# A change to a kernel

A Trainium2 kernel in raw Bass. Each change is traced through the code before it is run; then its result is given, and at the end why.

## The inputs

From the reference program:

~~~python
kernel_name = 'mk_hybrid_d1_jaxref_r8_a1f707'
~~~

The reference program's inputs, by name, type and shape:

~~~text
L0_attn_a_x: float32 [8, 512, 128]
L0_attn_a_Wq: float32 [128, 128]
L0_attn_a_Wk: float32 [128, 128]
L0_attn_a_Wv: float32 [128, 128]
L0_attn_a_g_scale: float32 []
L0_attn_b_Wq: float32 [128, 1024]
L0_attn_b_Wk: float32 [128, 1024]
L0_attn_b_Wv: float32 [128, 1024]
L0_attn_b_Wo: float32 [1024, 128]
L0_attn_b_rel_bias_table: float32 [32, 16]
L0_ffn_w_router: float32 [128, 8]
L0_ffn_w1: float32 [8, 128, 512]
L0_ffn_b1: float32 [8, 512]
L0_ffn_w2: float32 [8, 512, 128]
L0_ffn_b2: float32 [8, 128]
~~~

## The kernel

This version passes the check below. Parts that the changes do not touch are left out, as marked.

~~~python
import math
from contextlib import ExitStack
import numpy as np
import concourse.bass as bass
from concourse import mybir
F32 = mybir.dt.float32
F32R = mybir.dt.float32r
BF16 = mybir.dt.bfloat16
I32 = mybir.dt.int32
ALU = mybir.AluOpType
ACT = mybir.ActivationFunctionType
AX = mybir.AxisListType
P = 128
B, S, D = 8, 512, 128
TB = S // P
NT = B * TB
N_TOK = B * S
HEADS = 16
DA = D // HEADS
# ... lines 20 to 22 left out
GROUPS = HEADS // 4
HID = 512
HC = HID // P
E_N, TOPK = 8, 2
CAP = int(1.5 * 4 * 256 * TOPK / E_N)
CT = CAP // P
N_SLOT = E_N * CAP
ROW = D + 2
# ... lines 31 to 33 left out
BUCKETS = 32
REL = 1024
WREL = S + (TB - 1) * P
COPIES = 16
# ... lines 38 to 40 left out
    def __init__(self, sem, per, primed=True):
        self.sem, self.per, self.base = sem, per, self.BASE if primed else 0
# ... lines 43 to 46 left out
def prime(eng):
    while Signal.made:
        eng.sem_inc(Signal.made.pop().sem, Signal.BASE)
def wait(eng, signal, b, k):
    eng.wait_ge(signal.sem, signal.at(b, k))
class Chain:
    def __init__(self, eng, sem):
        self.eng, self.sem, self.n = eng, sem, 0
# ... lines 55 to 57 left out
    def hold(self):
        self.eng.wait_ge(self.sem, self.n)
# ... lines 60 to 64 left out
        self.step = Signal(sem(f"ln_step_{tag}"), 2 * TB)
# ... lines 66 to 69 left out
    return dict(stats=sb(f"ln_stats_{tag}", [P, TB, 6]), moments=sb(f"ln_moments_{tag}", [P, TB, 2]),
                var=sb(f"ln_vareps_{tag}", [P, TB]), rstd=sb(f"ln_r_{tag}", [P, TB]))
# ... lines 72 to 75 left out
class Router:
# ... lines 77 to 84 left out
    def __init__(self, nc, g, sb, sem, f, x, held, xT, bufs=1):
# ... lines 86 to 92 left out
        self.rows = [own(f"rows{n}", [P, TOPK, TB, ROW]) for n in range(bufs)]
        self.xT = xT
# ... lines 95 to 99 left out
        self.before = own("before", [P, TB + 1, E_N])
# ... lines 101 to 106 left out
        self.step = Signal(sem(f"r_step{f}"), self.SLOTS)
        self.pow_done = Signal(sem(f"r_pow{f}"), 1)
        self.turn_ps, self.logit_ps, self.count_ps = [Signal(sem(f"r_{n}{f}"), 1) for n in ("turn", "logits", "counts")]
        self.ex_ready = Signal(sem(f"r_ex{f}"), 1)
        self.copied = Signal(sem(f"r_copied{f}"), 1)
        self.scattered = Signal(sem(f"r_scattered{f}"), 16 * TOPK * TB, primed=False)
# ... lines 113 to 133 left out
    def norm_moments(self, dve, b):
        V = self.nc.vector
        wait(dve, self.step, b, self.STATS)
        dve.sem_inc(self.g["passed"], 1)
# ... lines 138 to 149 left out
    def copy_turned(self, dve, b, turned):
        wait(dve, self.turn_ps, b, 1)
        self.nc.vector.tensor_copy(self.xT[:, :], turned).then_inc(self.step.sem, 1)
# ... lines 153 to 158 left out
    def pick(self, dve, b, k):
        V, step = self.nc.vector, self.step
        values, at = ((self.ex, self.FIRST), (self.ex2, self.SECOND))[k]
        if k == 0:
            wait(dve, self.ex_ready, b, 1)
        V.tensor_reduce(self.m[:, k, :], values[:, :, :], AX.X, ALU.max).then_inc(step.sem, 1)
        wait(dve, step, b, at)
        V.tensor_tensor(self.eq[:, :, :], values[:, :, :], self.per_tile(self.m[:, k, :]), ALU.is_equal).then_inc(step.sem, 1)
        wait(dve, step, b, at + 1)
        V.tensor_tensor(self.rank[:, :, :], self.eq[:, :, :], self.per_expert(self.rev[:, :]), ALU.mult).then_inc(step.sem, 1)
        wait(dve, step, b, at + 2)
        V.tensor_reduce(self.wm[:, :], self.rank[:, :, :], AX.X, ALU.max).then_inc(step.sem, 1)
        wait(dve, step, b, at + 3)
        V.tensor_tensor(self.oh[:, k, :, :], self.per_expert(self.rev[:, :]), self.per_tile(self.wm[:, :]),
                        ALU.is_equal).then_inc(step.sem, 1)
        wait(dve, step, b, at + 4)
        if k == 0:
            V.scalar_tensor_tensor(out=self.ex2[:, :, :], in0=self.oh[:, 0, :, :], scalar=-2.0, in1=self.ex[:, :, :],
                                   op0=ALU.mult, op1=ALU.add).then_inc(step.sem, 1)
            wait(dve, step, b, at + 5)
    def run_counts(self, dve, b):
        V, step = self.nc.vector, self.step
# ... lines 181 to 185 left out
    def select(self, dve, b):
        for k in range(TOPK):
            self.pick(dve, b, k)
        self.run_counts(dve, b)
    def weigh(self, dve, b):
        V, step = self.nc.vector, self.step
# ... lines 192 to 195 left out
        V.tensor_tensor(self.rows[b % self.bufs][:, :, :, D], self.m[:, :, :], self.rtot[:, :].unsqueeze(1).to_broadcast([P, TOPK, TB]),
                        ALU.mult).then_inc(step.sem, 1)
        V.tensor_copy(self.rows[b % self.bufs][:, :, :, D + 1].bitcast(I32),
                      self.token_no[:, bass.ds(b * TB, TB), 0].unsqueeze(1).to_broadcast([P, TOPK, TB])).then_inc(step.sem, 1)
    def take_counts(self, dve, b, counts):
        V, step = self.nc.vector, self.step
        wait(dve, self.count_ps, b, 1)
        V.tensor_scalar(self.over[:, :, :], counts, float(CAP), float(2 * N_SLOT), ALU.is_ge, ALU.mult).then_inc(step.sem, 1)
        V.tensor_tensor(self.place[:, :, :], counts, self.per_expert(self.base[:, :]), ALU.add).then_inc(step.sem, 1)
    def address(self, dve, b):
        V, step = self.nc.vector, self.step
# ... lines 207 to 209 left out
        V.tensor_tensor(self.prod[:, :, :, :], self.oh[:, :, :, :],
                        self.place[:, :, :].unsqueeze(1).to_broadcast([P, TOPK, TB, E_N]), ALU.mult).then_inc(step.sem, 1)
# ... lines 212 to 215 left out
    def locate(self, dve, b, counts):
        self.weigh(dve, b)
        self.take_counts(dve, b, counts)
        self.address(dve, b)
    def turn(self, pe, b, turned, free):
        wait(pe, self.step, b, self.ROWS)
        free()
        for i in range(TB):
            last = self.nc.tensor.transpose(turned[:, i * P:(i + 1) * P], self.rows[b % self.bufs][:, 0, i, 0:D], self.g["ident"][:, :])
        last.then_inc(self.turn_ps.sem, 1)
    def logits(self, pe, b, out, free):
# ... lines 227 to 229 left out
        for i in range(TB):
            last = self.nc.tensor.matmul(out[:, i * E_N:(i + 1) * E_N], self.xT[:, i * P:(i + 1) * P], self.w[:, :],
                                         start=True, stop=True)
        last.then_inc(self.logit_ps.sem, 1)
    def counts(self, pe, b, out, free):
# ... lines 235 to 240 left out
    def exps(self, act, b):
        wait(act, self.step, b, self.SHIFTED)
        self.nc.scalar.activation(self.ex[:, :, :], self.shifted[:, :, :], ACT.Exp).then_inc(self.ex_ready.sem, 1)
# ... lines 244 to 247 left out
    def copy_rows(self, pool, b):
        wait(pool, self.step, b, self.ROWS)
        pool.sem_inc(self.g["passed_pool"], 1)
        self.nc.gpsimd.tensor_copy(self.rows[b % self.bufs][:, 1, :, 0:D], self.rows[b % self.bufs][:, 0, :, 0:D]).then_inc(self.copied.sem, 1)
    def scatter(self, pool, b, pieces=range(TOPK * TB)):
        wait(pool, self.copied, b, 1)
        wait(pool, self.step, b, self.SLOTS)
        pool.sem_inc(self.g["passed_pool"], 1)
        for piece in pieces:
            k, t = piece // TB, piece % TB
            self.nc.gpsimd.indirect_dma_start(
                self.g["slots"][self.f], bass.IndirectOffsetOnAxis(ap=self.slot[b % self.bufs][:, k, t:t + 1], axis=0),
                self.rows[b % self.bufs][:, k, t, :], None, bounds_check=N_SLOT - 1, oob_is_err=False).then_inc(self.scattered.sem, 16)
# ... lines 261 to 294 stand in the diff
        inv_sum = sb("inv_sum", [P, TB, 4])
        o_norm = sb("o_norm", [P, TB, 4, DA])
        zeros = sb("zeros", [P, TB * D])
        gs = sb("gs", [P, 1])
        gneg = sb("gneg", [P, 1])
        gbound = sb("gbound", [P, 1])
        score_ps = [ps(f"score_ps{n}", 2 * S) for n in range(2)]
        aux_ps = ps("aux_ps", 2 * S)
        o_ps = ps("o_ps", S)
        t_ps = ps("t_ps", S)
        w_in, w_ps, w_ready = sem("wa_in"), sem("wa_ps"), sem("wa_ready")
# ... lines 306 to 312 stand in the diff
        xT_ps = Signal(sem("xT_ps_a"), 1)
        xT_ready = Signal(sem("xT_ready_a"), 1)
        qk_ps = Signal(sem("qk_ps"), 1)
        v_ps = Signal(sem("v_ps"), 1)
        sq_ready = Signal(sem("sq_ready"), 1)
        v_staged = Signal(sem("v_staged"), 1)
        v_ready = Signal(sem("v_ready"), GROUPS)
# ... lines 320 to 325 left out
        stacks_in = [Signal(sem(f"stacks_in{i}"), 16 * 2) for i in range(GROUPS)]
        NCH = 32
        AT_PE, SQUARE_AT = [3, 5, 7, 17], 9
        ROUTE_MORE = dict(turn=23, logits=25, exps=28, counts=31)
        ROUTE_LAST = dict(turn=13, logits=15, exps=18, counts=25)
        s_ready = Signal(sem("s_ready"), NCH)
        p_ready = Signal(sem("p_ready"), NCH)
# ... lines 333 to 338 left out
        def store_rows(sp, b):
            wait(sp, res_done, b, GROUPS)
            sp.sem_inc(g["passed_sp"], 1)
            sp.dma_start(g["x_mid"].rearrange("(b t p) d -> b p t d", b=B, p=P)[bass.ds(b, 1), :, :, :].rearrange("o p t d -> (o p) t d"),
                         x_res[:, bass.ds(b * TB, TB), :]).then_inc(x_stored, 16)
        @block.sync
        def _(sp):
            x_all = g["x"].rearrange("b (t p) d -> p (b t) d", p=P)
            sp.dma_start(x_res[:, 0:TB, :], x_all[:, 0:TB, :]).then_inc(x_first, 16)
            for n, name in enumerate(("a_Wq", "a_Wk", "a_Wv")):
                sp.dma_start(w_raw[:, n, :], g[name]).then_inc(w_in, 16)
            sp.dma_start(gs[:, :], g["g_scale"].to_broadcast([P, 1])).then_inc(gs_in, 16)
            prime(sp)
            sp.dma_start(table[:, :], g["rel_table"]).then_inc(table_in, 16)
            sp.dma_start(onehot[:, :], g["onehot"]).then_inc(table_in, 16)
            sp.dma_start(x_res[:, TB:NT, :], x_all[:, TB:NT, :]).then_inc(x_rest, 16)
            sp.dma_start(g["e_b1"][:, :, :], g["b1"].rearrange("e (c p) -> p e c", p=P),
                         allow_slow_non_contiguous=True).then_inc(e_in, 16)
            sp.dma_start(g["e_b2"][:, :, :], g["b2"].rearrange("e d -> (e d)").unsqueeze(0).to_broadcast([P, E_N * D])
                         .rearrange("p (e d) -> p e d", d=D)).then_inc(e_in, 16)
            def parts_to_dram(b):
                for own, ready in enumerate((hi_ready, rest_ready)):
                    wait(sp, ready, b, 1)
                    sp.sem_inc(g["passed_sp"], 1)
                    for other in range(2):
                        sp.dma_start(q_dram[:, other, own].rearrange("h d t -> h d t"), parts[:, own, 0, :].bitcast(F32)).then_inc(parts_out.sem, 16)
                        if b >= 1:
                            sp.dma_start(k_dram[:, own, other].rearrange("h d t -> h d t"), parts[:, own, 1, :].bitcast(F32)).then_inc(parts_out.sem, 16)
                wait(sp, parts_out, b, 16 * 8)
                sp.sem_inc(g["passed_sp"], 1)
            def stacks(b):
                if b >= 2:
                    wait(sp, s_ready, b - 2, NCH)
                    sp.sem_inc(g["passed_sp"], 1)
                for grp in range(GROUPS):
                    for stack, dram in ((k_stack, k_dram), (q_stack, q_dram)):
                        sp.dma_start(stack[b % 2][:, grp, :].bitcast(F32),
                                     dram[4 * grp:4 * grp + 4].rearrange("h m n d t -> (h m n d) t")).then_inc(stacks_in[grp].sem, 16)
            def spread_bias():
# ... lines 378 to 390 stand in the diff
                    sp.sem_inc(g["passed_sp"], 1)
                if before:
                    store_rows(sp, b - 1)
                if b == 0:
                    spread_bias()
# ... lines 396 to 402 left out
            for n in range(B):
                blank(0, n, slots_clear)
            clear_y()
            batch(1, True)
            for n in range(B):
                blank(1, n, cleared)
# ... lines 409 to 411 left out
        @block.gpsimd
        def _(pool):
# ... lines 414 to 424 left out
            ch.link(nc.gpsimd.memset(blank_rows[:, :, :], 0.0))
            nc.gpsimd.iota(blank_rows[:, :, ROW - 1:ROW].bitcast(I32), pattern=[[0, CT], [0, 1]],
# ... lines 427 to 430 left out
            nc.gpsimd.memset(v_ext[:, :, :, DA:DA + 1], 1.0).then_inc(clear_a, 1)
            pool.wait_ge(clear_a, 2)
            def move_v(grp):
                heads = slice(4 * grp, 4 * grp + 4)
                nc.gpsimd.tensor_copy(v_ext[:, :, heads, 0:DA], v_stage[:, :, heads, :]).then_inc(v_ready.sem, 1)
# ... lines 436 to 439 left out
            def batch(b, before):
# ... lines 441 to 443 left out
                for grp in range(GROUPS):
                    wait(pool, av_done, b, 2 * grp + 2)
                    pool.sem_inc(g["passed_pool"], 1)
# ... lines 447 to 456 left out
            for grp in range(GROUPS):
                move_v(grp)
            inverse_std(TB, NT, 2)
# ... lines 460 to 463 left out
            def scatter_after(b, groups_done, part):
                wait(pool, av_done, B - 1, groups_done)
                pool.sem_inc(g["passed_pool"], 1)
# ... lines 467 to 484 left out
        def _(act):
            act.wait_ge(w_ps, 1)
            nc.scalar.activation(w3[:, :], t_ps[:, 0:3 * D], ACT.Copy).then_inc(w_ready, 1)
            act.wait_ge(gs_step, 2)
            def square(b):
                wait(act, qk_ps, b, 1)
                nc.scalar.activation(squares[:, :], aux_ps[:, :], ACT.Square).then_inc(sq_ready.sem, 1)
            def attend(b, before, more):
                at = ROUTE_MORE if more else ROUTE_LAST
                for c in range(NCH):
                    q = c // 4
                    wait(act, s_ready, b, c + 1)
# ... lines 497 to 502 left out
                    nc.scalar.activation(probs[q % 2][:, c % 4 // 2, pair:pair + 2, :].rearrange("p h t -> p (h t)"), score_ps[c % 2][:, :], ACT.Exp,
                                         bias=gbound[:, :]).then_inc(p_ready.sem, 1)
# ... lines 505 to 508 left out
            def bias_table():
                act.wait_ge(table_ps, 1)
                for q in range(2):
                    nc.scalar.activation(bias_rows[:, q * S:(q + 1) * S], score_ps[1][0:HEADS, q * S:(q + 1) * S],
                                         ACT.Copy, scale=-1.0).then_inc(table_sb, 1)
            def first_k_parts():
                for own, ready in enumerate((hi_ready, rest_ready)):
                    wait(act, ready, 0, 1)
                    act.sem_inc(g["passed_act"], 1)
                    for other in range(2):
                        act.dma_start(k_dram[:, own, other].rearrange("h d t -> h d t"), parts[:, own, 1, :].bitcast(F32)).then_inc(parts_out.sem, 16)
# ... lines 520 to 528 left out
        def _(dve):
# ... lines 530 to 534 left out
            def prepare(b, stage):
# ... lines 536 to 543 left out
                elif stage == 1:
                    wait(dve, xT_ps, b, 1)
                    nc.vector.tensor_copy(xT[:, :], aux_ps[:, 0:S]).then_inc(xT_ready.sem, 1)
                elif stage == 2:
                    wait(dve, v_ps, b, 1)
                    wait(dve, v_ready, 0, b * GROUPS)
                    nc.vector.tensor_copy(v_stage[:, :, :, :],
                                          (t_ps[:, :] if b == 0 else aux_ps[:, S:2 * S]).rearrange("p (t h d) -> p t h d", t=TB, h=HEADS)).then_inc(v_staged.sem, 1)
# ... lines 552 to 577 left out
                else:
                    wait(dve, qkT_ps, b, 1)
                    wait(dve, parts_out, 0, b * parts_out.per)
                    nc.vector.tensor_copy(parts[:, 0, :, :].rearrange("p n t -> p (n t)"), aux_ps[:, :]).then_inc(hi_ready.sem, 1)
# ... lines 582 to 585 left out
            def statistics(lo, hi, n):
                for t in range(lo, hi):
                    nc.vector.bn_stats(stats[:, t, :], x_res[:, t, :]).then_inc(ln_step, 1)
# ... lines 589 to 593 left out
            def take(b, grp):
                wait(dve, av_done, b, 2 * grp + 2)
                nc.vector.tensor_copy(o_sb[:, :], o_ps[:, :]).then_inc(o_copied.sem, 1)
            def finish(b, grp):
                wait(dve, oT_ps, b, grp + 1)
                o_t = t_ps[:, :].rearrange("p (t h w) -> p t h w", t=TB, h=4)
                nc.vector.reciprocal(inv_sum[:, :, :], o_t[:, :, :, DA]).then_inc(on_step.sem, 1)
# ... lines 601 to 609 left out
            counts = aux_ps[:, S + TB * E_N:S + 2 * TB * E_N].rearrange("p (t e) -> p t e", e=E_N)
            def batch(b, before):
# ... lines 612 to 615 left out
                if before:
                    finish(b - 1, 3)
                    wait(dve, res_done, b - 1, GROUPS)
# ... lines 619 to 639 left out
            def last_batch(b):
                take(b - 1, 3)
                finish(b - 1, 3)
                wait(dve, res_done, b - 1, GROUPS)
# ... lines 644 to 672 left out
            wait(dve, res_done, B - 1, GROUPS)
# ... lines 674 to 681 left out
        def _(pe):
# ... lines 683 to 688 left out
            def prepare(b, stage):
# ... lines 690 to 713 left out
                else:
                    wait(pe, unit_ready, b, 1)
                    for n in range(2):
                        for i in range(TB):
                            last = nc.tensor.transpose(aux_ps[:, n * S + i * P:n * S + (i + 1) * P],
                                                       qk_unit[:, i, n * D:(n + 1) * D], g["ident"][:, :])
                    last.then_inc(qkT_ps.sem, 1)
            def scores(b, c, before):
# ... lines 722 to 727 left out
                elif c == 1:
                    pe.wait_ge(table_sb, 2)
                for n in range(2):
                    r = 32 * (2 * (c % 2) + n)
                    last = nc.tensor.matmul(score_ps[c % 2][:, n * S:(n + 1) * S],
                                            k_stack[b % 2][r:r + 32, grp, kt * P:(kt + 1) * P],
                                            q_stack[b % 2][r:r + 32, grp, :], start=True, stop=True)
                last.then_inc(s_ready.sem, 1)
# ... lines 736 to 750 left out
            def to_tokens(b, grp):
# ... lines 752 to 754 left out
                else:
                    wait(pe, on_step, 0, b * 2 * GROUPS)
# ... lines 757 to 761 left out
            counts = aux_ps[:, S + TB * E_N:S + 2 * TB * E_N]
            def attend(b, before, more):
                at = ROUTE_MORE if more else ROUTE_LAST
                for q in range(8):
                    if before and q == 1:
                        to_tokens(b - 1, GROUPS - 1)
                    if q >= 3 and q % 2 == 1:
                        to_tokens(b, (q - 3) // 2)
                    for part in range(4):
# ... lines 771 to 783 left out
                        if before and c == at["counts"]:
                            r.counts(pe, b - 1, counts, lambda: None)
            def bias_table():
                pe.wait_ge(table_in, 32)
                for q in range(2):
                    last = nc.tensor.matmul(score_ps[1][0:HEADS, q * S:(q + 1) * S], table[:, :],
                                            onehot[:, q * S:(q + 1) * S], start=True, stop=True)
# ... lines 791 to 793 left out
            bias_table()
            prepare(0, 3)
            attend(0, False, True)
            for b in range(1, B - 1):
                attend(b, True, True)
            attend(B - 1, True, False)
            for n in range(2):
                values(B - 1, 7, n)
            to_tokens(B - 1, GROUPS - 1)
# ... lines 803 to 820 stand in the diff
        def sb(name, shape, dt=F32):
            return ctx.enter_context(nc.sbuf_tensor(f"{name}_f{f}", shape, dt))
        def ps(name, cols):
            return ctx.enter_context(nc.psum_tensor(f"{name}_f{f}", [P, cols], F32))
        two = range(2)
        w1, w2 = weights or (sb("w1", [D, E_N, HID]), sb("w2", [P, E_N, HC, D]))
        loaded = [sem(f"e_loaded{f}_{e}") for e in range(E_N)]
        rows = sb("rows", [P, E_N, CT, ROW])
        rT = [sb(f"rT{n}", [D, CAP]) for n in two]
        hT = [sb(f"hT{n}", [P, HC, CAP]) for n in two]
        o_b = [sb(f"o_b{n}", [P, CT, D]) for n in two]
        o_g = sb("o_g", [P, E_N, CT, D])
# ... lines 833 to 842 left out
        @block.sync
        def _(sp):
            if f == 1:
                before["bias_read"](sp)
            for e in range(E_N):
                sp.dma_start(w1[:, e, :], g["w1"][e]).then_inc(loaded[e], 16)
                sp.dma_start(w2[:, e, :, :], g["w2"][e].rearrange("(c p) d -> p c d", p=P)).then_inc(loaded[e], 16)
            before["rows"](sp)
# ... lines 851 to 864 stand in the diff
                pe.wait_ge(loaded[e], there)
                if e >= 1:
                    pe.wait_ge(rT_ready, e)
                for c in range(CT):
                    last = nc.tensor.transpose(T_ps[:, c * P:(c + 1) * P], rows[:, e, c, 0:D], g["ident"][:, :])
# ... lines 870 to 879 left out
            for e in range(E_N):
# ... lines 881 to 885 left out
                for c in range(CT):
# ... lines 887 to 892 left out
        @block.scalar
        def _(act):
            for e in range(E_N):
# ... lines 896 to 901 left out
                for m in range(HC):
                    act.wait_ge(h_ps, e * HC + m + 1)
                    nc.scalar.activation(hT[e % 2][:, m, :], H_ps[m][:, 0:CAP], ACT.Relu,
                                         bias=b1[:, e, m:m + 1]).then_inc(h_ready, 1)
        @block.vector
        def _(dve):
            for e in range(E_N):
# ... lines 909 to 911 left out
                nc.vector.tensor_tensor(o_b[e % 2][:, :, :], O_ps[e % 2][:, 0:CT * D].rearrange("p (c d) -> p c d", d=D),
                                        b2[:, e, :].unsqueeze(1).to_broadcast([P, CT, D]), ALU.add).then_inc(ob_ready, 1)
                dve.wait_ge(loaded[e], there)
                dve.wait_ge(ob_ready, e + 1)
                nc.vector.tensor_tensor(o_g[:, e, :, :], o_b[e % 2][:, :, :],
                                        rows[:, e, :, D:D + 1].to_broadcast([P, CT, D]), ALU.mult).then_inc(og_ready, 1)
        @block.gpsimd
        def _(pool):
            for e in range(E_N):
                pool.wait_ge(og_ready, e + 1)
                if e >= ways:
                    pool.wait_ge(sent[e % ways], 16 * CT * (e // ways))
                for c in range(CT):
                    nc.gpsimd.indirect_dma_start(targets[e % ways], bass.IndirectOffsetOnAxis(ap=rows[:, e, c, ROW - 1:ROW].bitcast(I32), axis=0),
                                                 o_g[:, e, c, :], None, bounds_check=N_TOK - 1, oob_is_err=False,
                                                 compute_op=ALU.add).then_inc(sent[e % ways], 16)
            for n in range(ways):
                pool.wait_ge(sent[n], 16 * CT * E_N // ways)
        return sent
def attention_b(nc, g, sem, block, sent):
    ctx = ExitStack()
    with ctx:
        def sb(name, shape, dt=F32):
            return ctx.enter_context(nc.sbuf_tensor(name, shape, dt))
        def ps(name, cols):
            return ctx.enter_context(nc.psum_tensor(name, [P, cols], F32))
# ... lines 938 to 944 left out
        xn = sb("xn_b", [P, TB, D])
        xT = sb("xT_b", [D, S])
        wq, wk, wv, wo, bias = (g["wb"][name] for name in ("wq", "wk", "wv", "wo", "bias"))
        v = sb("v_b", [P, TB, HEADS * DH])
# ... lines 949 to 953 left out
        low = [sb(f"low{n}", [P, 2, TB]) for n in two]
# ... lines 955 to 965 left out
        NS = PAIRS * TB
# ... lines 967 to 969 left out
        r = Router(nc, g, sb, sem, 1, x_ring, HELD, xn[:, :, :].rearrange("p t d -> p (t d)"))
# ... lines 971 to 973 left out
        s_ready = Signal(sem("s_ready_b"), NS)
# ... lines 975 to 990 left out
        ND = NS // 2
# ... lines 992 to 995 left out
        Y_AT = (3 + ND, 1)
# ... lines 997 to 999 left out
            n = d // 2 + 1
            return n if d % 2 == 0 and 0 <= n < PAIRS else None
        def laps(b, s, more):
            return [(b, s)] + ([(b + 1, s - ND)] if more else [])
        turned, logits, counts = r_ps[:, :], r_ps[:, 0:TB * E_N], r_ps[:, TB * E_N:2 * TB * E_N]
# ... lines 1005 to 1011 stand in the diff
            if not (isinstance(b, int) and b == 0 and k <= 0):
                wait(eng, signal, b, k)
        def own(s):
            return slice(s * DH, (s + 1) * DH)
        def await_crossing(eng, b, n, done):
            times = (b * PAIRS + n) // 2 + done
# ... lines 1018 to 1029 left out
        def store_out(sp, b):
            wait(sp, res_done, b, 1)
            sp.sem_inc(g["passed_sp"], 1)
            sp.dma_start(g["out"].rearrange("b (t p) d -> b p t d", p=P)[bass.ds(b, 1), :, :, :].rearrange("o p t d -> (o p) t d"),
                         x_tiles(b)).then_inc(x_out, 16)
        @block.sync
        def _(sp):
            prime(sp)
            x_mid, y_odd = (g[n].rearrange("(t p) d -> p t d", p=P) for n in ("x_mid", "y_odd"))
            def load_x(b):
                if b >= HELD:
                    wait(sp, r.step, b - HELD, r.ROWS)
                    sp.wait_ge(x_out, 16 * (b - HELD + 1))
                    sp.sem_inc(g["passed_sp"], 1)
                sp.dma_start(x_tiles(b), x_mid[:, b * TB:(b + 1) * TB, :]).then_inc(x_in[b % HELD], 16)
            def load_y(b):
                if b >= 1:
                    wait(sp, xT_ps, b - 1, 1)
                    sp.sem_inc(g["passed_sp"], 1)
                sp.dma_start(xn[:, :, :], y_odd[:, b * TB:(b + 1) * TB, :]).then_inc(y_in, 16)
            sp.wait_ge(sent[0], 16 * CT * E_N // 2)
            load_x(0)
            sp.wait_ge(sent[1], 16 * CT * E_N // 2)
# ... lines 1053 to 1056 left out
            def cross(b, n):
                wait(sp, blocked, b, WIDTH * (n + 1))
                since(sp, av_done, b, n - 1)
                sp.sem_inc(g["passed_sp"], 1)
# ... lines 1061 to 1063 left out
            def inverse_rows(b, n):
                wait(sp, inv_done, b, n + 1)
                sp.sem_inc(g["passed_sp"], 1)
# ... lines 1067 to 1072 left out
                sp.sem_inc(g["passed_sp"], 1)
                since(sp, ctx_ready, b, n - 1)
                sp.sem_inc(g["passed_sp"], 1)
                for s in two:
                    sp.dma_start(inv_row[n % 2][own(s), :],
                                 row[s].rearrange("t p -> (t p)").unsqueeze(0).to_broadcast([DH, S])).then_inc(inv_in[n % 2], 16)
# ... lines 1079 to 1096 left out
        def _(pool):
            for n in two:
                nc.gpsimd.memset(inv_pad[n][:, :], 0.0).then_inc(pad_clear, 1)
            def cross(b, n):
                wait(pool, blocked, b, WIDTH * (n + 1))
                since(pool, av_done, b, n - 1)
                pool.sem_inc(g["passed_pool"], 1)
# ... lines 1104 to 1139 left out
        def _(pe):
            pe.wait_ge(g["wb"]["loaded"], 16 * (4 + P // COPIES))
# ... lines 1142 to 1175 left out
            def scores(b, k):
# ... lines 1177 to 1183 left out
                last.then_inc(s_ready.sem, 1)
# ... lines 1185 to 1223 left out
            def extra(b, d, part, more):
# ... lines 1225 to 1233 left out
                elif pair_of(d) is not None:
                    project(b, pair_of(d), part)
            def step(b, s, more, routed=None):
                at = laps(b, s, more)
                for part in two:
                    for e, d in at:
                        if 0 <= d < ND:
                            scores(e, 2 * d + part)
                for part in two:
                    for e, d in at:
                        if 0 <= d - 1 < ND and part == 1:
# ... lines 1245 to 1247 left out
                    if routed is not None:
                        routing(routed, s + ND, part)
                for e, d in at:
                    if d % 2 == 0 and 0 <= d - 4 < ND:
# ... lines 1252 to 1257 left out
            def routing(b, d, part):
                if (d, part) == ROUTE["turn"]:
                    r.turn(pe, b, turned, lambda: wait(pe, qk_ready, b + 1, 10) if b + 1 < B else wait(pe, res_done, b, 1))
                elif (d, part) == ROUTE["logits"]:
                    r.logits(pe, b, logits, lambda: wait(pe, qk_ready, b + 1, 12) if b + 1 < B else None)
                elif (d, part) == ROUTE["counts"]:
                    r.counts(pe, b, counts, lambda: wait(pe, qk_ready, b + 1, 16) if b + 1 < B else None)
# ... lines 1265 to 1274 left out
        @block.scalar
        def _(act):
            def copy_xT(b):
                since(act, qk_ps, b, 0)
                wait(act, xT_ps, b, 1)
                nc.scalar.activation(xT[:, :], m_ps[:, :], ACT.Copy).then_inc(xT_ready.sem, 1)
# ... lines 1281 to 1286 left out
            def copy_qk(b, n, part):
                if part == 0:
                    since(act, s_ready, b, 4 * n - 4)
# ... lines 1290 to 1299 left out
            def exps(b, k, s):
                n, i = k // TB, k % TB
                if i == 0 and s == 0:
                    since(act, inv_ready, b, n - 1)
                wait(act, low_ready, b, 2 * k + s + 1)
                nc.scalar.activation(tile[(b * NS + k) % RING][s][:, :], tile[(b * NS + k) % RING][s][:, :], ACT.Exp,
                                     bias=low[n % 2][:, s, i:i + 1], scale=-1.0,
                                     accum_out=sums[n % 2][:, s, i:i + 1]).then_inc(p_ready.sem, 1)
            def extra(b, d, part):
                if (d, part) == X_AT:
                    copy_xT(b)
                elif v_at(b, d, part) is not None:
                    copy_v(b, v_at(b, d, part))
                elif pair_of(d) is not None:
# ... lines 1314 to 1319 stand in the diff
                            copy_pT(e, 2 * (d - 1) + part)
                    if part == 0:
                        for e, d in at:
                            if 0 <= d < ND:
                                exps(e, 2 * d, 0)
                    for e, d in at:
                        extra(e, d, part)
                    if part == 0:
                        continue
                    for e, d in at:
                        if 0 <= d < ND:
# ... lines 1331 to 1338 stand in the diff
                for d in range(FIRST, LAST):
                    step(b, d, True, b - 1)
            for d in range(FIRST, LAST):
                step(B - 1, d, False, B - 2)
            r.exps(act, B - 1)
        @block.vector
        def _(dve):
            def whole(b):
                dve.wait_ge(x_in[b % HELD], 16 * (b // HELD + 1))
                dve.wait_ge(y_in, 16 * (b + 1))
                nc.vector.tensor_tensor(x_tiles(b), x_tiles(b), xn[:, :, :], ALU.add).then_inc(x_whole.sem, 1)
# ... lines 1350 to 1353 left out
            def norm_moments(b):
                wait(dve, ln.step, b, TB)
                dve.sem_inc(g["passed"], 1)
# ... lines 1357 to 1360 left out
            def norm_rows(b):
# ... lines 1362 to 1365 left out
                for i in range(TB):
                    nc.vector.tensor_scalar(xn[:, i, :], x_tiles(b)[:, i, :], lnb["moments"][:, i, 0:1],
# ... lines 1368 to 1374 left out
            def lowest(b, k, s):
# ... lines 1376 to 1378 left out
                if s == 0:
                    wait(dve, s_ready, b, k + 1)
                dve.sem_inc(g["passed"], 1)
                nc.vector.tensor_tensor_reduce(out=tile[(b * NS + k) % RING][s][:, :], in0=s_ps[k % 2][s][:, :],
                                               in1=bias[:, h, off:off + S], scale=1.0, scalar=3.0e38,
                                               op0=ALU.add, op1=ALU.min,
                                               accum_out=low[n % 2][:, s, i:i + 1]).then_inc(low_ready.sem, 1)
            def block(b, k):
# ... lines 1387 to 1415 left out
            def routing(b, d):
                if d == ROUTE["stats"]:
                    wait(dve, res_done, b, 1)
                    r.norm_stats(dve, b)
                    r.norm_moments(dve, b)
                if d == ROUTE["rows"]:
                    r.norm_rows(dve, b)
                if d == ROUTE["copy"]:
                    wait(dve, xT_ps, min(b + 1, B - 1), 1)
# ... lines 1425 to 1433 stand in the diff
                if d == ROUTE["take"]:
                    r.take_counts(dve, b, tiles(counts))
                if d == ROUTE["address"]:
                    r.address(dve, b)
            def step(b, s, more, routed=None):
                at = laps(b, s, more)
                for e, d in at:
                    if 5 <= d < 5 + ND and d % 2 == 1:
                        finish(e, (d - 5) // 2)
                for part in two:
                    for e, d in at:
                        if 0 <= d < ND:
                            for s_ in two:
                                lowest(e, 2 * d + part, s_)
                    for e, d in at:
                        if 0 <= d - 1 < ND:
                            block(e, 2 * (d - 1) + part)
                    for e, d in at:
                        if part == 0 and 2 <= d < 2 + ND and d % 2 == 0:
# ... lines 1453 to 1463 left out
                if routed is not None:
                    routing(routed, s + ND)
# ... lines 1466 to 1470 left out
            dve.wait_ge(g["wb"]["loaded"], 16 * (4 + P // COPIES))
# ... lines 1472 to 1483 left out
        def bias_read(sp):
            wait(sp, low_ready, B - 1, 2 * NS)
            sp.sem_inc(g["passed_sp"], 1)
        def before_rows(sp):
            store_out(sp, B - 1)
# ... lines 1489 to 1495 stand in the diff
        def sem(name):
            return ctx.enter_context(nc.semaphore(name))
        def sb(name, shape, dt=F32):
            return ctx.enter_context(nc.sbuf_tensor(name, shape, dt))
        g["ident"] = sb("ident", [P, P])
        g["ones"] = sb("ones_sq", [P, P])
        g["upper"] = sb("upper", [P, P])
        g["neg_half"] = sb("neg_half", [P, NT])
# ... lines 1504 to 1508 left out
        g["passed_sp"] = sem("passed_sp")
        g["passed_pool"] = sem("passed_pool")
        g["passed_act"] = sem("passed_act")
        g["bias_skew"] = nc.dram_tensor("bias_skew", (HEADS, COPIES + 1, REL), F32, kind="Internal").ap()
        g["q_parts"] = nc.dram_tensor("q_parts", (HEADS, 2, 2, DA, S), F32, kind="Internal").ap()
        g["k_parts"] = nc.dram_tensor("k_parts", (HEADS, 2, 2, DA, S), F32, kind="Internal").ap()
        g["inv_rows"] = nc.dram_tensor("inv_rows", (PAIRS, 2, TB, P), F32, kind="Internal").ap()
        g["slots"] = [nc.dram_tensor(f"slots{f}", (N_SLOT, ROW), F32, kind="Internal").ap() for f in range(2)]
        g["x_mid"] = nc.dram_tensor("x_mid", (N_TOK, D), F32, kind="Internal").ap()
        g["y_odd"] = nc.dram_tensor("y_odd", (N_TOK, D), F32, kind="Internal").ap()
        block = ctx.enter_context(nc.Block())
        with ExitStack() as late:
            def hold(name, shape, side="right"):
                return late.enter_context(nc.sbuf_tensor(name, shape, F32, side=side))
            g["wb"] = dict(wq=hold("wq", [D, HEADS * DH]), wk=hold("wk", [D, HEADS * DH]), wv=hold("wv", [D, HEADS * DH]),
                           wo=hold("wo", [P, PAIRS, D]), loaded=sem("wb_in"))
# ... lines 1525 to 1538 stand in the diff
def bucket_onehot():
    rel = np.arange(-(S - 1), REL - (S - 1))
    n, exact = BUCKETS // 2, BUCKETS // 4
    dist = np.abs(rel)
    far = np.log(np.maximum(dist, 1).astype(np.float32) / np.float32(exact)) / np.float32(math.log(128 / exact)) * np.float32(n - exact)
    far = np.where(dist < exact, 0, far).astype(np.int32) + exact
    bucket = (rel > 0) * n + np.where(dist < exact, dist, np.minimum(far, n - 1))
    return (np.arange(BUCKETS)[:, None] == bucket[None, :]).astype(np.float32)
# ... lines 1547 to 1550 left out
def kernel(**inputs):
# ... lines 1552 to 1562 left out
    arrays["in_onehot"] = bucket_onehot()
    g["onehot"] = nc.dram_tensor("in_onehot", (BUCKETS, REL), F32, kind="ExternalInput").ap()
# ... lines 1565 to 1568 left out
~~~

## The check

Each version is built for the chip and then run in the instruction-level simulator with its race detector on. The run must end, and the outputs must be finite and agree with the reference within bounds. A version can fail by a data race, a semaphore race, a deadlock, NaN or inf, wrong values, a read of memory that it has not written, or a refusal by the build. The simulator fills memory that was never written with NaN and refuses most reads of bytes that still belong to an earlier tile. The race detector takes semaphore waits and drains, with what follows from them, as order. Queue order serves between TensorE's matmuls and transposes, except in the row-tile case below; on another engine it does not order a compute instruction's write after an earlier compute instruction's read, whatever the distance. It also counts as data races, when nothing orders them, two engines on one PSUM bank and 32-partition quadrant, reads included; two matmuls from different row tiles of one tiling mode into one bank and quadrant; and two Pool instructions in which different Q7 cores both read or both write the same 16 partitions, the cores being counted from each operand's start partition. A wait on an engine's compute instruction covers its earlier compute instructions. Most reads of SBUF or PSUM bytes last written under another tensor's name are refused, padding included.

## Change 1, to the kernel above

~~~diff
--- before.py
+++ after.py
@@ -261,34 +261,38 @@
     def landed(self, pool, b):
         wait(pool, self.scattered, b, 16 * TOPK * TB)
         pool.sem_inc(self.rows_free.sem, 1)
-def attention_a(nc, g, sem, block):
+def attention_a(nc, g, sem, block, bias):
     ctx = ExitStack()
     with ctx:
         def sb(name, shape, dt=F32):
             return ctx.enter_context(nc.sbuf_tensor(name, shape, dt))
         def ps(name, cols):
             return ctx.enter_context(nc.psum_tensor(name, [P, cols], F32))
-        x_res = g["x_res"]
+        xn = sb("xn_a", [P, TB, D])
+        xT = sb("xT_a", [D, S])
+        w_raw = sb("w_raw", [P, 3, P])
+        w3 = sb("w3", [P, 3 * D])
+        squares = sb("squares", [P, TB * 2 * D])
+        qk_unit = sb("qk_unit", [P, TB, 2 * D])
+        parts = sb("parts", [P, 2, 2, S], F32R)
+        q_stack = [sb(f"q_stack{n}", [P, GROUPS, S], F32R) for n in range(2)]
+        k_stack = [sb(f"k_stack{n}", [P, GROUPS, S], F32R) for n in range(2)]
+        v_stage = sb("v_stage", [P, TB, HEADS, DA])
+        x_res = sb("x_res", [P, NT, D])
+        blank_rows = sb("blank_rows", [P, CT, ROW])
+        bias_rows = sb("bias_rows", [HEADS, REL])
+        onehot = sb("bucket_onehot", [BUCKETS, REL])
+        table = sb("bias_table", [BUCKETS, HEADS])
         r = Router(nc, g, sb, sem, 0, x_res, B, sb("xT_r0", [D, S]), bufs=2)
         stats, moments = sb("ln_stats_a", [P, NT, 6]), sb("ln_moments_a", [P, NT, 2])
         var, rstd = sb("ln_vareps_a", [P, NT]), sb("ln_r_a", [P, NT])
         ln_step, ln_var, ln_rstd = sem("ln_step_a"), sem("ln_var_a"), sem("ln_rstd_a")
         xn_ready = Signal(sem("xn_ready_a"), TB)
-        xn = sb("xn_a", [P, TB, D])
-        xT = sb("xT_a", [D, S])
-        w_raw = sb("w_raw", [P, 3, P])
-        w3 = sb("w3", [P, 3 * D])
-        squares = sb("squares", [P, TB * 2 * D])
         norms = sb("norms", [P, TB * 2 * HEADS])
         norms_c = sb("norms_c", [P, TB * 2 * HEADS])
         inv_norms = sb("inv_norms", [P, TB * 2 * HEADS])
         newton = sb("newton", [P, TB * 2 * HEADS])
         newton2 = sb("newton2", [P, TB * 2 * HEADS])
-        qk_unit = sb("qk_unit", [P, TB, 2 * D])
-        parts = sb("parts", [P, 2, 2, S], F32R)
-        q_stack = [sb(f"q_stack{n}", [P, GROUPS, S], F32R) for n in range(2)]
-        k_stack = [sb(f"k_stack{n}", [P, GROUPS, S], F32R) for n in range(2)]
-        v_stage = sb("v_stage", [P, TB, HEADS, DA])
         v_ext = sb("v_ext", [P, TB, HEADS, VW])
         probs = [sb(f"probs_a{n}", [P, 2, 4, S]) for n in range(2)]
         o_sb = sb("o_sb", [P, S])
@@ -306,7 +310,6 @@
         x_first, x_rest, e_in, const_step = sem("x_first"), sem("x_rest"), sem("e_in"), sem("const_step")
         zero_ready = sem("zero_ready")
         table_in, table_ps, table_sb = sem("table_in"), sem("table_ps"), sem("table_sb")
-        blank_rows, bias_rows, onehot, table = g["blank"], g["rows"], g["onehot_sb"], g["table_sb"]
         cleared, slots_clear, x_stored = sem("cleared"), sem("slots_clear"), sem("x_stored")
         gs_in, gs_step = sem("gs_in"), sem("gs_step")
         clear_a = sem("clear_a")
@@ -378,13 +381,13 @@
                 sp.wait_ge(table_sb, 2)
                 sp.sem_inc(g["passed_sp"], 1)
                 sp.dma_start(g["bias_skew"][:, 0:COPIES, :],
-                             g["rows"][:, :].unsqueeze(1).to_broadcast([HEADS, COPIES, REL])).then_inc(cleared, 16)
+                             bias_rows[:, :].unsqueeze(1).to_broadcast([HEADS, COPIES, REL])).then_inc(cleared, 16)
             def clear_y():
                 for n in range(B):
                     sp.dma_start(g["y_odd"].rearrange("(b p r) d -> b p (r d)", b=B, p=P)[n], zeros[:, :]).then_inc(cleared, 16)
             def blank(f, n, done):
                 sp.dma_start(g["slots"][f][bass.ds(n * CAP, CAP), :].rearrange("(p r) w -> p (r w)", p=P),
-                             g["blank"][:, :, :].rearrange("p r w -> p (r w)")).then_inc(done, 16)
+                             blank_rows[:, :, :].rearrange("p r w -> p (r w)")).then_inc(done, 16)
             def batch(b, before):
                 for grp in range(GROUPS):
                     wait(sp, stacks_in[grp], b, 16 * 2)
@@ -803,18 +806,30 @@
             r.turn(pe, B - 1, turned, lambda: None)
             r.logits(pe, B - 1, logits, lambda: None)
             r.counts(pe, B - 1, counts, lambda: None)
+        flat = g["bias_skew"].rearrange("h c r -> h (c r)")
+        step = P // COPIES
+        def load_bias(sp, parts):
+            for n in parts:
+                low = P - 1 - n
+                part = flat[:, low:low + COPIES * (REL - step)].rearrange("h (p r) -> p h r", r=REL - step)[:, :, 0:WREL]
+                sp.dma_start(bias[n:P:step, :, :], part).then_inc(g["wb"]["loaded"], 16)
         def before_rows(sp):
             wb = g["wb"]
             for name in ("wv", "wq", "wk"):
                 sp.dma_start(wb[name][:, :], g["b_W" + name[1]]).then_inc(wb["loaded"], 16)
             sp.dma_start(wb["wo"][:, :, :], g["b_Wo"].rearrange("(n p) d -> p n d", p=P)).then_inc(wb["loaded"], 16)
+            sp.wait_ge(cleared, 16 * (1 + 2 * B))
+            wait(sp, s_ready, B - 1, NCH)
+            sp.sem_inc(g["passed_sp"], 1)
+            load_bias(sp, range(0, step - 2))
             store_rows(sp, B - 1)
-            sp.wait_ge(cleared, 16 * (1 + 2 * B))
             sp.wait_ge(x_stored, 16 * B)
             sp.wait_ge(e_in, 32)
             wait(sp, r.scattered, B - 1, r.scattered.per)
             sp.sem_inc(g["passed_sp"], 1)
-        return before_rows
+        def rest(sp):
+            load_bias(sp, range(step - 2, step))
+        return dict(rows=before_rows, rest=rest)
 def experts(nc, g, sem, block, f, targets, weights, before):
     ctx = ExitStack()
     with ctx:
@@ -851,14 +866,7 @@
             src = g["slots"][f].rearrange("(e c p) w -> e p c w", e=E_N, p=P)
             for e in range(E_N):
                 sp.dma_start(rows[:, e, :, :], src[e]).then_inc(loaded[e], 16)
-            if f == 0:
-                wb = g["wb"]
-                flat = g["bias_skew"].rearrange("h c r -> h (c r)")
-                step = P // COPIES
-                for n in range(step):
-                    low = P - 1 - n
-                    part = flat[:, low:low + COPIES * (REL - step)].rearrange("h (p r) -> p h r", r=REL - step)[:, :, 0:WREL]
-                    sp.dma_start(wb["bias"][n:P:step, :, :], part).then_inc(wb["loaded"], 16)
+            before["rest"](sp)
         @block.tensor
         def _(pe):
             def turn(e):
@@ -1005,7 +1013,7 @@
         def tiles(t):
             return t.rearrange("p (t e) -> p t e", e=E_N)
         ROUTE = dict(stats=20, rows=22, turn=(23, 1), copy=23, logits=(25, 1), shift=25,
-                     exps=26, pick=27, runs=28, counts=(29, 1), take=29, address=30)
+                     exps=26, first=26, second=28, runs=28, counts=(29, 1), take=29, address=30)
         R_STEPS = range(20, 31)
         PIECES = [range(2 * n, 2 * n + 2) for n in range(4)]
         def since(eng, signal, b, k):
@@ -1314,6 +1322,8 @@
                     copy_qk(b, pair_of(d), part)
             def step(b, s, more, routed=None):
                 at = laps(b, s, more)
+                if routed is not None and s + ND == ROUTE["exps"]:
+                    r.exps(act, routed)
                 for part in two:
                     for e, d in at:
                         if 0 <= d - 1 < ND and part == 1:
@@ -1331,8 +1341,6 @@
                             exps(e, 2 * d, 1)
                             exps(e, 2 * d + 1, 0)
                             exps(e, 2 * d + 1, 1)
-                if routed is not None and s + ND == ROUTE["exps"]:
-                    r.exps(act, routed)
             for d in range(LEAD, LAST):
                 step(0, d, d >= FIRST)
             for b in range(1, B - 1):
@@ -1425,9 +1433,10 @@
                     r.copy_turned(dve, b, turned)
                 if d == ROUTE["shift"]:
                     r.shift(dve, b, tiles(logits))
-                if d == ROUTE["pick"]:
-                    for k in range(TOPK):
-                        r.pick(dve, b, k)
+                if d == ROUTE["first"]:
+                    r.pick(dve, b, 0)
+                if d == ROUTE["second"]:
+                    r.pick(dve, b, 1)
                 if d == ROUTE["runs"]:
                     r.run_counts(dve, b)
                     r.weigh(dve, b)
@@ -1489,7 +1498,9 @@
             sp.wait_ge(x_out, 16 * B)
             wait(sp, r.scattered, B - 1, r.scattered.per)
             sp.sem_inc(g["passed_sp"], 1)
-        return dict(bias_read=bias_read, rows=before_rows)
+        def rest(sp):
+            pass
+        return dict(bias_read=bias_read, rows=before_rows, rest=rest)
 def build(nc, g):
     ctx = ExitStack()
     with ctx:
@@ -1525,14 +1536,11 @@
             with ExitStack() as first:
                 weights = [first.enter_context(nc.sbuf_tensor(name, shape, F32, side="right"))
                            for name, shape in (("w1_f0", [D, E_N, HID]), ("w2_f0", [P, E_N, HC, D]))]
-                with ExitStack() as early:
-                    g["x_res"] = early.enter_context(nc.sbuf_tensor("x_res", [P, NT, D], F32))
-                    g["blank"] = early.enter_context(nc.sbuf_tensor("blank_rows", [P, CT, ROW], F32))
-                    g["rows"] = early.enter_context(nc.sbuf_tensor("bias_rows", [HEADS, REL], F32))
-                    g["onehot_sb"] = early.enter_context(nc.sbuf_tensor("bucket_onehot", [BUCKETS, REL], F32))
-                    g["table_sb"] = early.enter_context(nc.sbuf_tensor("bias_table", [BUCKETS, HEADS], F32))
-                    before = dict(rows=attention_a(nc, g, sem, block))
-                g["wb"]["bias"] = hold("bias", [P, HEADS, WREL], "left")
+                with ExitStack() as later:
+                    bias = later.enter_context(nc.sbuf_tensor("bias", [P, HEADS, WREL], F32))
+                before = attention_a(nc, g, sem, block, bias)
+                hold("bias_room", [P, HEADS, WREL], "left")
+                g["wb"]["bias"] = bias
                 sent = experts(nc, g, sem, block, 0, [g["x_mid"], g["y_odd"]], weights, before)
             before = attention_b(nc, g, sem, block, sent)
         experts(nc, g, sem, block, 1, [g["out"].rearrange("b s d -> (b s) d")], None, before)
~~~

### Trace

1. Hunks in order.
- `attention_a` takes `bias`; the SBUF allocation order changes: `xn` … `v_stage` first, then `x_res`, `blank_rows`, `bias_rows`, `onehot`, `table` as local tensors.
- The unpacking of `g["blank"]` and its siblings goes; `spread_bias` and `blank` use the local names.
- `load_bias` is new; `before_rows` waits on `cleared` and `s_ready`, loads parts 0 to 5 into `bias`, then calls `store_rows`; `rest` loads parts 6 and 7. Semaphore `wb["loaded"]`.
- `experts` calls `before["rest"](sp)` in place of the eight loads.
- `ROUTE`: `pick=27` becomes `first=26`, `second=28`.
- ScalarE: `r.exps` moves from the end of `step` to its start.
- VectorE: the two picks run at separate steps.
- `attention_b` returns an empty `rest`.
- `build`: `bias` is allocated and released before `attention_a`; `bias_room` is held afterwards.

2. Where does `bias` lie? `WREL = 512 + 3*128 = 896`, so `[P, 16, 896]` fp32 is 57344 bytes per partition. The `later` stack releases it at once, so the first tensors of `attention_a` start at the same address. Bytes per partition, from the start of `bias`:
- `xn_a` 2048, ends 2048
- `xT_a` 2048, ends 4096
- `w_raw` 1536, ends 5632
- `w3` 1536, ends 7168
- `squares` 4096, ends 11264
- `qk_unit` 4096, ends 15360
- `parts` 8192, ends 23552
- `q_stack0`, `q_stack1` 8192 each, end 39936
- `k_stack0`, `k_stack1` 8192 each, end 56320
- `v_stage` 2048, ends 58368

`bias` covers everything through `k_stack1` and 1024 bytes of `v_stage`. `x_res` starts at 58368, past 57344, so `store_rows(sp, B - 1)` reads bytes that `load_bias` leaves alone. All sizes are multiples of 512, so small alignments add no padding.

3. Does `bias_room` protect the same bytes later? After `attention_a` returns, its stack is released and the left side is back where `later` began. `bias_room` has the same shape and takes those 57344 bytes; the expert tensors follow it. The DMAs write under the name `bias`, and `in1=bias[:, h, off:off + S]` reads under that name through `g["wb"]["bias"] = bias`. No printed line touches `bias_room`. How the builder treats a handle whose context has closed is not printed.

4. Coverage and counts. `step = 128 // 16 = 8`. `range(0, 6)` and `range(6, 8)` give eight DMAs, each on partitions `n:128:8`, 16 of them, together all 128. With four weight loads the total is 12 × 16 = 192, equal to `16 * (4 + P // COPIES)`. For n = 0 the source slice ends at 127 + 16 × 1016 = 16383, inside 17 × 1024, and row 15 reads at most 127 + 15240 + 895 = 16262, below the unwritten copy at 16384. Both readers of `wb` wait for the full 192.

5. Source order. `sp.wait_ge(cleared, 16 * (1 + 2 * B))` is 272: one `spread_bias` DMA, eight from `clear_y`, eight from `blank(1, n, cleared)`. It now precedes `load_bias`, so `bias_skew` has landed before the read. All 17 are issued earlier on the same queue in the `attention_a` section, so moving the wait above `store_rows` makes no cycle.

6. Can the early write overtake the stacks? `wait(sp, s_ready, B - 1, NCH)` is met by `last.then_inc(s_ready.sem, 1)` on the last score matmul of batch 7. The Trainium skill (TensorE: Matmul & The Clock Gate) states that matmuls complete in program order, and the check lets a wait cover earlier instructions of the engine. All reads of `q_stack` and `k_stack` are therefore finished. The DMA writes of the stacks are covered by the `stacks_in` waits in the sync `batch`, and those of batch 7 by the scores that consume them.

7. The preparation buffers. TensorE reads `w3`, `xT`, and `qk_unit` in `prepare`, run for batch 7 inside `attend(6, True, True)`, earlier on the same engine. The VectorE writes of `xT` and `qk_unit` precede through `xT_ready` and `unit_ready`. `squares` is written on ScalarE and feeds the norms behind `unit_ready`; those lines are left out. `parts` is read by the DMAs of `parts_to_dram(7)`, closed by `wait(sp, parts_out, b, 16 * 8)` on the same sequencer; the four of `first_k_parts` count into the same 8 for batch 0.

8. `v_stage`, first 1024 bytes: can `move_v` for batch 7 still read when `load_bias` writes? Its completion is `v_ready`. The reads by `move_v(grp)` feed `values`, and `values(B - 1, 7, n)` stands after the last scores on TensorE, so a wait there would not order a late move of group 3 before `s_ready` at 32. In Pool's `batch` each group waits `av_done, b, 2 * grp + 2`, after which `v_ext` of that group is free for the next batch; batch 0 is moved by the printed loop ahead. On that shape batch 7 is moved during batch 6. The calls and the `v_ready` waits in `values` are left out. A wait on `v_ready` by `values(7, 0)` or later, before chunk 31, is not printed, so the race is neither shown nor excluded.

9. The late parts. `rest` issues after `before_rows`, which has passed `s_ready` and `r.scattered` of batch 7, so parts 6 and 7 are ordered at least as well as parts 0 to 5. For f = 1 the removed block did nothing and held no waits; `rest` passes.

10. ScalarE move. `r.exps` at the start of step 26 waits `SHIFTED`, produced by `r.shift` at the end of VectorE step 25, behind logits at TensorE (25, 1). Does that chain need ScalarE step 26? `r.logits` waits `qk_ready, b + 1, 12`. With `FIRST` and the meaning of that count left out, the printed schedule puts logits in step 25, where TensorE depends on ScalarE work of the same or earlier steps. `pick(0)` at the end of VectorE step 26 waits `ex_ready`, given at the start of ScalarE step 26; the old position would have been later, the new one is in front.

11. VectorE counts. The order on `step.sem` stays shift, pick 0, pick 1, `run_counts`, `weigh`; at d = 28 the `second` test precedes `runs`. Steps 26 and 28 lie in `range(20, 31)`. `ex` is rewritten one batch later only after `SHIFTED` of that batch, which covers the earlier VectorE reads. TensorE counts at (29, 1) still follows step 28. The tail `r.exps(act, B - 1)` is unchanged; the matching VectorE tail is left out.

12. Space. `x_res` and the small tensors only move within the left side during `attention_a`. In `experts` for f = 0 `bias_room` replaces `bias`, and nothing grows.

13. Weighing. No printed line shows a certain fault. The riskiest new access is `load_bias(sp, range(0, step - 2))` writing over live addresses of `attention_a`; `wait(sp, s_ready, B - 1, NCH)` closes it for the stacks and preparation buffers. The remaining doubt is a race with `move_v` on `v_stage`, then a cycle from the earlier `r.exps`. The forecast is a pass.

Verdict before the run: it passes the check (chance of passing: 66 in 100).

### Result

The version passed the check. It also gave the right result on a Trainium2 chip.

## Why change 1 passed

A near version read memory that it had not written, or went out of bounds:

~~~text
RuntimeError: Attempt to read data for sbuf tensor bias (id: 86) accessed memory that's potentially conflicting with
  - bias_ahead (line 1540, 
~~~

From that version to this one:

~~~diff
--- before.py
+++ after.py
@@ -1538,7 +1538,8 @@
                            for name, shape in (("w1_f0", [D, E_N, HID]), ("w2_f0", [P, E_N, HC, D]))]
                 with ExitStack() as later:
-                    bias = later.enter_context(nc.sbuf_tensor("bias_ahead", [P, HEADS, WREL], F32))
+                    bias = later.enter_context(nc.sbuf_tensor("bias", [P, HEADS, WREL], F32))
                 before = attention_a(nc, g, sem, block, bias)
-                g["wb"]["bias"] = hold("bias", [P, HEADS, WREL], "left")
+                hold("bias_room", [P, HEADS, WREL], "left")
+                g["wb"]["bias"] = bias
                 sent = experts(nc, g, sem, block, 0, [g["x_mid"], g["y_odd"]], weights, before)
             before = attention_b(nc, g, sem, block, sent)
~~~

The change loads the bias table early, into SBUF bytes that the tensors of `attention_a` also occupy, and reads it two phases later. That needs the same name at the write and at the read. The check states the rule: most reads of SBUF or PSUM bytes last written under another tensor's name are refused.

In the near version `load_bias` wrote through the handle named `bias_ahead`, while `g["wb"]["bias"] = hold("bias", ...)` handed `attention_b` a second tensor of the same shape. No printed line writes under that second name. The message names this pair: a read of `bias` conflicting with `bias_ahead`. The reader is likely `in1=bias[:, h, off:off + S]` in `lowest`; the message gives no instruction.

The passing version keeps one handle. `g["wb"]["bias"] = bias` makes the tensor that the eight DMAs write the tensor that is read. `hold("bias_room", [P, HEADS, WREL], "left")` only reserves the 57344 bytes per partition, so that the tensors of `experts` for f = 0 and of `attention_b` are placed elsewhere. The message reports the slot held at the same point in the near version, there named `bias`, as conflicting with the earlier allocation, so the two overlap.

The other danger is the overwrite of live `attention_a` buffers, which `wait(sp, s_ready, B - 1, NCH)` orders for the stacks. The near version on a chip: not run. If both names share one address the data would likely be right there.

The trace in hindsight. Step 3 decided it: write and read both go under the name `bias`, and `bias_room` only holds the space. Step 6 closed the overwrite of the stacks. 

The pass settles three open doubts: the closed handle is usable (step 3), the race detector found no race with `move_v` on `v_stage` (step 8), and the earlier `r.exps` makes no cycle (step 10).

Steps 2 and 3 assumed that released left-side space is reused from the same address. Step 7 (`squares`, and where `prepare` runs for batch 7), step 8 (when batch 7 is moved), step 10 (`FIRST`, `qk_ready`) and the tail in step 11 rested on left-out lines.

To carry over. When a raw Bass change prefetches into SBUF space that is allocated, released and reserved again, check that the later reader uses the very handle the DMAs wrote and that the reservation is only a placeholder. Then list the tensors that lie under those bytes in between and find the wait that follows their last access.
